# A change to a kernel

A Trainium2 kernel in Tile for eight cores. Each change is traced through the code before it is run; then its result is given, and at the end why.

## The inputs

From the reference program:

~~~python
kernel_name = 'mk_cond_resid_d2_seqx_r8_e40bfb'
~~~

The reference program's inputs, by name, type and shape, before any split over the cores:

~~~text
x: bfloat16 [8, 256, 128]
cond_256: bfloat16 [8, 32]
L0_cond_rms_w: bfloat16 [128]
L0_cond_wg_W: bfloat16 [128, 8]
L0_cond_wg_b: bfloat16 [8]
L0_cond_gg_W: bfloat16 [32, 8]
L0_cond_gg_b: bfloat16 [8]
L0_cond_W1: bfloat16 [8, 128, 256]
L0_cond_b1: bfloat16 [8, 256]
L0_cond_W2: bfloat16 [8, 256, 256]
L0_cond_b2: bfloat16 [8, 256]
L0_cond_W3: bfloat16 [8, 256, 128]
L0_cond_b3: bfloat16 [8, 128]
L1_cond_q_right: bfloat16 [4, 32]
L1_cond_spectral_gate: bfloat16 [1, 1, 1, 32]
~~~

## The kernel

This version passes the check below.

~~~python
import ml_dtypes
import numpy as np
import concourse.bass as bass
from concourse import mybir
F32 = mybir.dt.float32
BF = mybir.dt.bfloat16
ALU = mybir.AluOpType
ACTF = mybir.ActivationFunctionType
AX = mybir.AxisListType
ENG = mybir.EngineType
def input_shard_spec():
    return {"x": (("core_a", "core_b", "hbm"), None, None)}
SIGN_RIGHT = [[1, 1, 1, 1], [-1, 1, -1, 1], [-1, 1, 1, -1], [-1, -1, 1, 1]]
SIGN_LEFT = [[1, 1, 1, 1], [-1, 1, 1, -1], [-1, -1, 1, 1], [-1, 1, -1, 1]]
CONJ = [1, -1, -1, -1]
def _consts():
    c = np.zeros((128, 64), np.float32)
    for p in range(128):
        k, q = divmod(p, 32)
        c[p, q] = 1.0
        for j in range(4):
            i = j ^ k
            c[p, 32 + j * 4 + i] = SIGN_RIGHT[j][k] * CONJ[i]
            c[p, 48 + j * 4 + i] = SIGN_LEFT[k][j]
    return c
def kernel(tc, ins, outs):
    nc = tc.nc
    x, out = ins["x"], outs[0]
    cdram = nc.inline_tensor(_consts().astype(ml_dtypes.bfloat16), name="kconsts")
    with (
        tc.sbuf_pool(name="sb", bufs=1) as sb,
        tc.psum_pool(name="pz", bufs=6) as pz,
        tc.psum_pool(name="pm", bufs=1) as pm,
        tc.manual_schedule(engines={ENG.PE, ENG.DVE, ENG.Activation, ENG.SP, ENG.Pool}),
    ):
        W1 = ins["L0_cond_W1"][:, :, :].rearrange("e h m -> h e m")
        W2 = ins["L0_cond_W2"][:, :, :].rearrange("e (p k) n -> p e k n", k=2)
        W3 = ins["L0_cond_W3"][:, :, :].rearrange("e (p k) h -> p e k h", k=2)
        xs = sb.tile([128, 2, 128], BF, name="xs")
        cst = sb.tile([128, 64], BF, name="cst")
        small = sb.tile([128, 4, 32], BF, name="small")
        condc = sb.tile([128, 1], BF, name="condc")
        condT = sb.tile([32, 8], BF, name="condT")
        cwt = sb.tile([128, 256], BF, name="cwt")
        wg = sb.tile([128, 8], BF, name="wg")
        rms = sb.tile([128, 1], BF, name="rms")
        gw = sb.tile([128, 8], BF, name="gw")
        b1 = sb.tile([128, 256], BF, name="b1")
        b2 = sb.tile([128, 256], BF, name="b2")
        b3 = sb.tile([128, 128], BF, name="b3")
        ident = sb.tile([128, 128], BF, name="ident")
        zero = sb.tile([128, 512], BF, name="zero")
        eps = sb.tile([128, 2], F32, name="eps")
        w1t, w2t, w3t = {}, {}, {}
        def load(src, eng, store, lo, hi, shape, name):
            t = sb.tile([128, hi - lo] + shape, BF, name=f"{name}_{lo}")
            eng.dma_start(t[:], src[:, lo:hi])
            for e in range(lo, hi):
                store[e] = t[:, e - lo]
        nc.vector.memset(ident[:], 1.0)
        nc.vector.memset(zero[:], 0.0)
        nc.vector.memset(b1[:], 0.0)
        nc.vector.memset(b2[:], 0.0)
        nc.vector.memset(gw[:], 0.0)
        nc.vector.memset(b3[:], 0.0)
        nc.vector.memset(small[:], 0.0)
        nc.scalar.preload_act_table_set("natural_log_exp_and_others")
        nc.sync.dma_start(xs[:], x[0].rearrange("(s j) h -> s j h", j=2))
        load(W1, nc.sync, w1t, 0, 2, [256], "w1")
        nc.sync.dma_start(b1[0:8], ins["L0_cond_b1"][:, :])
        load(W1, nc.sync, w1t, 2, 4, [256], "w1")
        load(W2, nc.sync, w2t, 0, 1, [2, 256], "w2")
        load(W2, nc.sync, w2t, 1, 3, [2, 256], "w2")
        nc.sync.dma_start(condT[:], ins["cond_256"][:, :].rearrange("b q -> q b"))
        nc.sync.dma_start(gw[0:32], ins["L0_cond_gg_W"][:, :])
        load(W3, nc.sync, w3t, 0, 2, [2, 128], "w3")
        load(W1, nc.sync, w1t, 4, 6, [256], "w1")
        load(W2, nc.sync, w2t, 3, 5, [2, 256], "w2")
        load(W1, nc.sync, w1t, 6, 8, [256], "w1")
        nc.sync.dma_start(cst[:], cdram[:, :])
        load(W3, nc.sync, w3t, 2, 4, [2, 128], "w3")
        load(W2, nc.sync, w2t, 5, 6, [2, 256], "w2")
        load(W3, nc.sync, w3t, 4, 6, [2, 128], "w3")
        load(W2, nc.sync, w2t, 6, 7, [2, 256], "w2")
        load(W3, nc.sync, w3t, 6, 8, [2, 128], "w3")
        load(W2, nc.sync, w2t, 7, 8, [2, 256], "w2")
        nc.sync.dma_start(b3[0:8], ins["L0_cond_b3"][:, :])
        nc.vector.memset(eps[:, 0:1], 1e-6)
        nc.vector.memset(eps[:, 1:2], 1e-8)
        nc.vector.memset(condc[:], 0.0)
        nc.vector.memset(condc[32:34], 1.0)
        cwb = sb.tile([128, 2, 128], BF, name="cwb")
        nc.vector.memset(cwb[:], 0.0)
        x2 = [sb.tile([128, 2, 128], BF, name=f"x2_{hf}") for hf in range(2)]
        for hf in range(2):
            nc.vector.memset(x2[hf][:], 0.0)
        pid = nc.vector.partition_id()
        nc.gpsimd.dma_start(wg[:], ins["L0_cond_wg_W"][:, :])
        nc.gpsimd.affine_select(ident[:], ident[:], pattern=[[-1, 128]], compare_op=ALU.is_equal, fill=0.0, base=0, channel_multiplier=1)
        nc.gpsimd.dma_start(rms[:], ins["L0_cond_rms_w"][:].unsqueeze(1))
        nc.gpsimd.dma_start(gw[32:33], ins["L0_cond_gg_b"][:].unsqueeze(0))
        nc.gpsimd.dma_start(gw[33:34], ins["L0_cond_wg_b"][:].unsqueeze(0))
        nc.gpsimd.dma_start(b2[0:8], ins["L0_cond_b2"][:, :])
        nc.gpsimd.dma_start(small[0:8], ins["cond_256"][:, :].unsqueeze(1).broadcast_to([8, 4, 32]))
        nc.gpsimd.dma_start(small[8:12], ins["L1_cond_q_right"][:, :].unsqueeze(1).broadcast_to([4, 4, 32]))
        nc.gpsimd.dma_start(
            small[12:13],
            ins["L1_cond_spectral_gate"][:, :, :, :].rearrange("a b c q -> (a b c) q").unsqueeze(1).broadcast_to([1, 4, 32]),
        )
        warm = pz.tile([128, 512], F32, name="warm", tag="z")
        def spin(n, cols=256):
            for _ in range(n):
                nc.tensor.matmul(warm[:, 0:cols], zero[:, 0:128], zero[:, 0:cols], start=True, stop=True)
        def psum_misc(shape, dt, name, slot=0):
            return pm.tile(shape, dt, name=name, tag=f"misc{slot}")
        spin(7)
        xt = [sb.tile([128, 128], BF, name=f"xt{j}") for j in range(2)]
        for j in range(2):
            xt_ps = psum_misc([128, 128], BF, f"xt_ps{j}", j)
            nc.tensor.transpose(xt_ps[:], xs[:, j, :], ident[:])
            nc.vector.tensor_copy(xt[j][:], xt_ps[:])
        def bias_columns(src, name):
            if name == "b1t":
                ps = warm[:, 256:272].rearrange("p (j e) -> p j e", j=2)
            else:
                ps = psum_misc([128, 2, 8], F32, f"{name}_ps")[:]
            sv = src[:].rearrange("r (p j) -> r p j", j=2)
            for j in range(2):
                nc.tensor.matmul(ps[:, j, :], sv[:, :, j], ident[:, 0:8], start=True, stop=True)
            t = sb.tile([128, 2, 8], F32, name=name)
            nc.vector.tensor_copy(t[:], ps)
            return t
        spin(1)
        b1t = bias_columns(b1, "b1t")
        ss = sb.tile([128, 2], F32, name="ss")
        sq = [sb.tile([128, 128], BF, name=f"sq{j}") for j in range(2)]
        for j in range(2):
            nc.scalar.activation(sq[j][:], xs[:, j, :], ACTF.Square, accum_out=ss[:, j : j + 1])
        rr = sb.tile([128, 2], F32, name="rr")
        nc.scalar.activation(rr[:], ss[:], ACTF.Ln, scale=1.0 / 128, bias=eps[:, 0:1])
        nc.scalar.activation(rr[:], rr[:], ACTF.Exp, scale=-0.5)
        h1s, h2s, zs, acc = {}, {}, {}, {}
        def relu(eng, dst, src, bias):
            if eng == "A":
                nc.scalar.activation(dst, src, ACTF.Relu, bias=bias)
            else:
                (nc.vector if eng == "D" else nc.gpsimd).tensor_scalar(dst, src, bias, 0.0, ALU.add, ALU.max)
        def unit(e):
            return ident[:, e : e + 1].broadcast_to([128, 256])
        def L1(e, z=None):
            wv = w1t[e].rearrange("h (p j) -> h p j", j=2)
            z = z or pz.tile([128, 2, 256], F32, name=f"z1_{e}", tag="z")
            for j in range(2):
                for t in range(2):
                    nc.tensor.matmul(z[:, j, t * 128 : t * 128 + 128], wv[:, :, j], xt[t][:], start=True, stop=True)
            zs[1, e] = z
        def L2(e, bias_rhs=None, z=None, js=(0, 1)):
            wv = w2t[e].rearrange("m k (p j) -> m k p j", j=2)
            bv = b2[:].rearrange("r (p j) -> r p j", j=2)
            z = z or pz.tile([128, 2, 256], F32, name=f"z2_{e}", tag="z")
            for j in js:
                if bias_rhs is not None:
                    nc.tensor.matmul(z[:, j, :], bv[:, :, j], bias_rhs, start=True, stop=False)
                for k in range(2):
                    nc.tensor.matmul(z[:, j, :], wv[:, k, :, j], h1s[e][k], start=k == 0 and bias_rhs is None, stop=k == 1)
            zs[2, e] = z
        def evac(store, l, e, eng, biases):
            if biases is None:
                t = sb.tile([128, 2, 256], BF, name=f"h{l}_{e}")
                if eng == "A":
                    nc.scalar.activation(t[:], zs[l, e][:], ACTF.Relu)
                else:
                    nc.vector.tensor_scalar(t[:], zs[l, e][:], 0.0, None, ALU.max)
                store[e] = [t[:, j, :] for j in range(2)]
            else:
                store[e] = [sb.tile([128, 256], BF, name=f"h{l}_{e}_{j}")[:] for j in range(2)]
                for j in range(2):
                    relu(eng, store[e][j], zs[l, e][:, j, :], biases[:, j, e : e + 1])
        def R1(e, eng, plain=False, part=None):
            if part is None:
                evac(h1s, 1, e, eng, None if plain else b1t)
            else:
                evac_part(h1s, 1, e, eng, b1t, part)
        def evac_part(store, l, e, eng, biases, part):
            if part == 0:
                store[e] = [sb.tile([128, 256], BF, name=f"h{l}_{e}_{j}")[:] for j in range(2)]
            relu(eng, store[e][part], zs[l, e][:, part, :], biases[:, part, e : e + 1])
        def R2(e, eng, plain=False, part=None):
            if part is None:
                evac(h2s, 2, e, eng, None if plain else b2t)
            else:
                evac_part(h2s, 2, e, eng, b2t, part)
        def R2_scaled(e, w):
            t = sb.tile([128, 2, 256], BF, name=f"h2_{e}")
            scaled_relu(t[:], zs[2, e][:], w.unsqueeze(1).broadcast_to([128, 2, 256]))
            h2s[e] = [t[:, j, :] for j in range(2)]
        def scaled_relu(dst, src, w):
            nc.vector.scalar_tensor_tensor(dst, src, 0.0, w, ALU.max, ALU.mult)
        def L3(e, y=None):
            y = y or pz.tile([128, 2, 128], F32, name=f"y_{e}", tag="z")
            for j in range(2):
                for k in range(2):
                    nc.tensor.matmul(y[:, j, :], h2s[e][k][:, j * 128 : (j + 1) * 128], w3t[e][:, k, :], start=k == 0, stop=k == 1)
            zs[3, e] = y
        def ACC(e, last=False, prev_e=None):
            for j in range(2):
                a = sb.tile([128, 128], BF if last else F32, name=f"acc_{e}_{j}")
                prev = xs[:, j, :] if e == 0 else acc[e - 1 if prev_e is None else prev_e, j][:]
                nc.vector.scalar_tensor_tensor(a[:], zs[3, e][:, j, :], cw[:, j, e : e + 1], prev, ALU.mult, ALU.add)
                acc[e, j] = a
        wv0 = w1t[0].rearrange("h (p j) -> h p j", j=2)
        z0 = [pz.tile([128, 256], F32, name=f"z1_0_{j}", tag="z") for j in range(2)]
        for t in range(2):
            for j in range(2):
                nc.tensor.matmul(z0[j][:, t * 128 : t * 128 + 128], wv0[:, :, j], xt[t][:], start=True, stop=True)
        h1s[0] = []
        for j in range(2):
            h1s[0].append(sb.tile([128, 256], BF, name=f"h1_0_{j}")[:])
            relu("AD"[j], h1s[0][j], z0[j][:], b1t[:, j, 0:1])
        wgh = sb.tile([128, 2, 8], BF, name="wgh")
        wgf = sb.tile([128, 8], F32, name="wgf")
        nc.vector.tensor_tensor(wgh[:, 0, :], wg[:], rms[:].broadcast_to([128, 8]), ALU.mult)
        nc.vector.tensor_tensor(wgf[:], wg[:], rms[:].broadcast_to([128, 8]), ALU.mult)
        nc.vector.tensor_tensor(wgh[:, 1, :], wgf[:], wgh[:, 0, :], ALU.subtract)
        nc.vector.tensor_copy(condc[0:32], condT[:, bass.ds(pid, 1)])
        L1(1)
        R1(1, "A")
        L1(2)
        R1(2, "D")
        L1(3)
        R1(3, "A")
        L2(0)
        b2t = bias_columns(b2, "b2t")
        R2(0, "A")
        lg_ps = psum_misc([128, 3, 8], F32, "lg_ps", 1)
        lgb = sb.tile([128, 8], F32, name="lgb")
        for j in range(2):
            for l in range(2):
                nc.tensor.matmul(lg_ps[:, j, :], xt[j][:], wgh[:, l, :], start=l == 0, stop=l == 1)
        nc.tensor.matmul(lg_ps[:, 2, :], condc[:].broadcast_to([128, 128]), gw[:], start=True, stop=True)
        nc.vector.tensor_copy(lgb[:], lg_ps[:, 2, :])
        lt = sb.tile([128, 2, 8], F32, name="lt")
        for j in range(2):
            nc.vector.scalar_tensor_tensor(lt[:, j, :], lg_ps[:, j, :], rr[:, j : j + 1], lgb[:], ALU.mult, ALU.add)
        m8 = sb.tile([128, 2, 8], F32, name="m8")
        for j in range(2):
            nc.vector.max(m8[:, j, :], lt[:, j, :])
        ls = sb.tile([128, 2, 8], F32, name="ls")
        nc.vector.tensor_tensor(ls[:], lt[:], m8[:, :, 0:1].broadcast_to([128, 2, 8]), ALU.subtract)
        mk = sb.tile([128, 2, 8], F32, name="mk")
        nc.vector.tensor_tensor(mk[:], lt[:], m8[:, :, 1:2].broadcast_to([128, 2, 8]), ALU.is_ge)
        ex = sb.tile([128, 2, 8], F32, name="ex")
        L2(1)
        L1(4)
        R1(4, "A", part=0)
        nc.scalar.activation(ex[:], ls[:], ACTF.Exp)
        R1(4, "A", part=1)
        R2(1, "D", part=0)
        L2(2)
        L1(5)
        L3(0)
        se = sb.tile([128, 2], F32, name="se")
        nc.vector.reduce_sum(se[:], ex[:], axis=AX.X)
        nc.gpsimd.tensor_tensor(mk[:], mk[:], ex[:], ALU.mult)
        nc.vector.reciprocal(se[:], se[:])
        cw = sb.tile([128, 2, 8], F32, name="cw")
        for j in range(2):
            nc.vector.tensor_tensor(
                cwb[:, j, :].rearrange("p (n e) -> p n e", e=32)[:, :, 0:8],
                mk[:, j, :].unsqueeze(1).broadcast_to([128, 4, 8]),
                se[:, j : j + 1].unsqueeze(2).broadcast_to([128, 4, 8]),
                ALU.mult,
            )
        nc.vector.tensor_tensor(cw[:], mk[:], se[:].unsqueeze(2).broadcast_to([128, 2, 8]), ALU.mult)
        R2(1, "D", part=1)
        rep_ps = psum_misc([128, 13], F32, "rep_ps")
        nc.tensor.matmul(rep_ps[:], small[:].rearrange("r j q -> r (j q)"), ident[:, 0:13], start=True, stop=True)
        rep = sb.tile([128, 13], F32, name="rep")
        nc.scalar.copy(rep[:], rep_ps[:])
        sqr = sb.tile([128, 2, 8], F32, name="sqr")
        nrm = sb.tile([128, 2], F32, name="nrm")
        v = sb.tile([128, 2, 4, 4], F32, name="v")
        va = sb.tile([128, 2, 4], F32, name="va")
        mats = sb.tile([128, 2, 4, 32], BF, name="mats")
        rot = sb.tile([128, 128], BF, name="rot")
        nc.gpsimd.memset(sqr[:, 0, 4:8], 0.0)
        nc.gpsimd.tensor_tensor(sqr[:, 0, 0:4], rep[:, 8:12], rep[:, 8:12], ALU.mult)
        nc.gpsimd.tensor_tensor(sqr[:, 1, :], rep[:, 0:8], rep[:, 0:8], ALU.mult)
        for w in (4, 2):
            nc.gpsimd.tensor_tensor(sqr[:, :, 0:w], sqr[:, :, 0:w], sqr[:, :, w : 2 * w], ALU.add)
        nc.gpsimd.tensor_tensor(nrm[:].unsqueeze(2), sqr[:, :, 0:1], sqr[:, :, 1:2], ALU.add)
        for n, cols in ((0, slice(8, 12)), (1, slice(0, 4))):
            tab = cst[:, 32 + 16 * n : 48 + 16 * n].rearrange("p (j i) -> p j i", i=4)
            nc.gpsimd.tensor_tensor(v[:, n], tab, rep[:, cols].unsqueeze(1).broadcast_to([128, 4, 4]), ALU.mult)
        vv = v[:].rearrange("p n j i -> p (n j) i")
        nc.gpsimd.tensor_tensor(vv[:, :, 0:2], vv[:, :, 0:2], vv[:, :, 2:4], ALU.add)
        nc.gpsimd.tensor_tensor(va[:].rearrange("p n j -> p (n j)").unsqueeze(2), vv[:, :, 0:1], vv[:, :, 1:2], ALU.add)
        R2(2, "A")
        L2(3)
        ACC(0)
        R1(5, "A", part=0)
        y1 = pz.tile([128, 2, 128], F32, name="y_1", tag="z")
        L1(6)
        cwt_ps = psum_misc([128, 256], BF, "cwt_ps")
        z4 = psum_misc([128, 2, 256], F32, "z2_4", 1)
        L2(4, z=z4, js=(0,))
        def by_half(t, j):
            return t.rearrange("p (h j q) -> p h j q", h=2, j=2)[:, :, j, :]
        for j in range(2):
            nc.tensor.transpose(by_half(cwt_ps[:], j), cwb[:, j, :], ident[:])
        L2(4, z=z4, js=(1,))
        nc.scalar.copy(cwt[:], cwt_ps[:])
        R1(5, "A", part=1)
        nc.scalar.activation(nrm[:], nrm[:], ACTF.Ln, bias=eps[:, 1:2])
        nc.scalar.activation(nrm[:], nrm[:], ACTF.Exp, scale=-0.5)
        L3(1, y1)
        R1(6, "D")
        ACC(1)
        R2(3, "A")
        nc.gpsimd.tensor_tensor(nrm[:, 0:1], nrm[:, 0:1], rep[:, 12:13], ALU.mult)
        nc.gpsimd.tensor_tensor(va[:], va[:], nrm[:].unsqueeze(2).broadcast_to([128, 2, 4]), ALU.mult)
        for n in range(2):
            nc.gpsimd.tensor_tensor(
                mats[:, n],
                cst[:, 0:32].unsqueeze(1).broadcast_to([128, 4, 32]),
                va[:, n, :].unsqueeze(2).broadcast_to([128, 4, 32]),
                ALU.mult,
            )
        L3(2)
        L1(7)
        R1(7, "A")
        cws = sb.tile([128, 3, 256], BF, name="cws")
        for d in range(3):
            nc.vector.stream_shuffle(cws[:, d, :].bitcast(mybir.dt.uint32), cwt[:].bitcast(mybir.dt.uint32), [5 + d] * 32)
        R2(4, "A")
        def halves(t):
            return t.rearrange("p (j h q) -> p h j q", j=2, h=2)
        def L2_biased(z, e, src, bias=True):
            wv = w2t[e].rearrange("m k (p j) -> m k p j", j=2)
            bv = b2[:].rearrange("r (p j) -> r p j", j=2)
            n = z.shape[2]
            for j in range(2):
                if bias:
                    nc.tensor.matmul(z[:, j, :], bv[:, :, j], unit(e)[:, 0:n], start=True, stop=False)
                for k in range(2):
                    nc.tensor.matmul(z[:, j, :], wv[:, k, :, j], src(k), start=k == 0 and not bias, stop=k == 1)
        def L2_half(e, hf, pool=pz, tag="z", bias=True):
            z = pool.tile([128, 2, 128], F32, name=f"z2_{e}_{hf}", tag=tag)
            L2_biased(z[:], e, lambda k: halves(h1s[e][k])[:, hf], bias)
            zs[2, e, hf] = z[:]
        def R2_two_steps(e, hf):
            r = sb.tile([128, 2, 128], BF, name=f"r2_{e}_{hf}")
            for j in range(2):
                relu("A", r[:, j, :], zs[2, e, hf][:, j, :], b2t[:, j, e : e + 1])
            return r
        def scale(e, hf, r):
            t = sb.tile([128, 2, 128], BF, name=f"h2_{e}_{hf}")
            nc.vector.tensor_tensor(t[:], r[:], cws[:, e - 5, hf * 128 : hf * 128 + 128].unsqueeze(1).broadcast_to([128, 2, 128]), ALU.mult)
            h2s[e, hf] = t[:]
        def R2_half(e, hf):
            t = sb.tile([128, 2, 128], BF, name=f"h2_{e}_{hf}")
            scaled_relu(t[:], zs[2, e, hf], cws[:, e - 5, hf * 128 : hf * 128 + 128].unsqueeze(1).broadcast_to([128, 2, 128]))
            h2s[e, hf] = t[:]
        x2_ps = [None, None]
        def x2_terms(hf, e, last=False):
            for k in range(2):
                nc.tensor.matmul(x2_ps[hf][:], w3t[e][:, k, :], (h2s[e, hf][:, k, :] if (e, hf) != (7, 1) else h2_7[k][:]), start=False, stop=last and k == 1)
        def x2_first(hf):
            nc.tensor.matmul(x2_ps[hf][:], b3[:], cwt[:, hf * 128 : hf * 128 + 128], start=True, stop=False)
            for j in range(2):
                    nc.tensor.matmul(x2_ps[hf][:, j * 64 : j * 64 + 64], ys3[:, j, :], ident[:, hf * 64 : hf * 64 + 64], start=False, stop=False)
        def x2_ys(hf, last):
            for j, a in enumerate(ys):
                nc.tensor.matmul(x2_ps[hf][:, j * 64 : j * 64 + 64], a, ident[:, hf * 64 : hf * 64 + 64], start=False, stop=last and j == 1)
        mine = [sb.tile([128, 2, 128], BF, name=f"mine{hf}") for hf in range(2)]
        every = sb.tile([128, 8, 256], BF, name="every")
        rows = [slice(64 * hf, 64 * hf + 64) for hf in range(2)]
        def rotate(hf):
            for j in range(2):
                fin = pz.tile([128, 128], F32, name=f"fin_{j}_{hf}", tag="z")
                nc.tensor.matmul(fin[:], x2[hf][:, j, :], rot[:], start=True, stop=True)
                if j == 1:
                    nc.scalar.copy(mine[hf][rows[hf], j, :], fin[rows[hf]])
                else:
                    nc.vector.tensor_copy(mine[hf][rows[hf], j, :], fin[rows[hf]])
        def scaled_y(e):
            t = sb.tile([128, 2, 128], BF, name=f"ys{e}")
            for j in range(2):
                nc.scalar.activation(t[:, j, :], zs[3, e][:, j, :], ACTF.Copy, scale=cw[:, j, e : e + 1])
            return t
        L2_half(5, 0, pm, "misc0")
        L2_half(5, 1, bias=False)
        ACC(2)
        R2_half(5, 0)
        L2_half(6, 0)
        R2_half(6, 0)
        L3(3)
        ys3 = scaled_y(3)
        L2_half(6, 1)
        L2_half(7, 0)
        R2_half(7, 0)
        L3(4)
        ACC(4, last=True, prev_e=2)
        ys = [acc[4, j][:] for j in range(2)]
        r5 = R2_two_steps(5, 1)
        h51 = sb.tile([128, 2, 128], BF, name="h2_5_1")
        for j in range(2):
            nc.gpsimd.tensor_tensor(h51[:, j, :], r5[:, j, :], cws[:, 0, 128:256], ALU.mult)
        h2s[5, 1] = h51[:]
        rot_ps = psum_misc([128, 128], F32, "rot_ps")
        nc.tensor.matmul(rot_ps[:], mats[:, 0].rearrange("p j q -> p (j q)"), mats[:, 1].rearrange("p j q -> p (j q)"), start=True, stop=False)
        nc.tensor.matmul(rot_ps[:], ident[:], ident[:], start=False, stop=True)
        nc.scalar.copy(rot[:], rot_ps[:])
        wv7 = w2t[7].rearrange("m k (p j) -> m k p j", j=2)
        z7 = [pz.tile([128, 128], F32, name=f"z2_7_1_{j}", tag="z") for j in range(2)]
        h2_7 = [sb.tile([128, 128], BF, name=f"h2_7_1_{j}") for j in range(2)]
        def L2_last(j):
            nc.tensor.matmul(z7[j][:], b2[:].rearrange("r (p j) -> r p j", j=2)[:, :, j], unit(7)[:, 0:128], start=True, stop=False)
            for k in range(2):
                nc.tensor.matmul(z7[j][:], wv7[:, k, :, j], halves(h1s[7][k])[:, 1], start=False, stop=k == 1)
        x2_ps[0] = pz.tile([128, 128], F32, name="x2_ps0", tag="z")
        x2_first(0)
        x2_terms(0, 5)
        x2_terms(0, 6)
        x2_terms(0, 7)
        L2_last(0)
        x2_ys(0, True)
        nc.scalar.copy(x2[0][:, :, 0:64], x2_ps[0][:].rearrange("p (j q) -> p j q", j=2))
        L2_last(1)
        R2_half(6, 1)
        for j in range(2):
            scaled_relu(h2_7[j][:], z7[j][:], cws[:, 2, 128:256])
        x2_ps[1] = pz.tile([128, 128], F32, name="x2_ps1", tag="z")
        x2_first(1)
        x2_ys(1, False)
        rotate(0)
        x2_terms(1, 6)
        x2_terms(1, 5)
        x2_terms(1, 7, last=True)
        nc.scalar.copy(x2[1][:, :, 64:128], x2_ps[1][:].rearrange("p (j q) -> p j q", j=2))
        rotate(1)
        ov = out[:, :, :].rearrange("c (p j) h -> p c (j h)", j=2)
        pieces = [(n // 2, slice(32 * n, 32 * n + 32)) for n in range(4)]
        with tc.collective(replica_groups=[list(range(8))], shared_outs=[every[r] for _, r in pieces], sems=4) as cc:
            for n, (hf, r) in enumerate(pieces):
                cc.remote_dma_broadcast_einops(every[r], mine[hf][r].rearrange("p j h -> p (j h)"), remote_sem=cc.sems[n], repeat="R p f -> S p R f")
            for n, (_, r) in enumerate(pieces):
                cc.wait_inc(cc.sems[n], 16, acquire=[every[r]])
        for _, r in pieces:
            nc.sync.dma_start(ov[r], every[r])
~~~

## The check

Each version is built for the chip and then run in the instruction-level simulator with its race detector on. The run must end, and the outputs must be finite and agree with the reference within bounds. A version can fail by a data race, a semaphore race, a deadlock, NaN or inf, wrong values, a read of memory that it has not written, or a refusal by the build. The simulator fills memory that was never written with NaN and refuses most reads of bytes that still belong to an earlier tile. Tile gives a tile its slot at its first write; tiles of one tag take their slots in the order in which the code first writes them, while other ready work may be reordered; a deadlock over slots is found when the kernel is built.

## Change 1, to the kernel above

~~~diff
--- before.py
+++ after.py
@@ -50,7 +50,7 @@
         b3 = sb.tile([128, 128], BF, name="b3")
         ident = sb.tile([128, 128], BF, name="ident")
         zero = sb.tile([128, 512], BF, name="zero")
-        eps = sb.tile([128, 2], F32, name="eps")
+        eps = sb.tile([128, 1], F32, name="eps")
         w1t, w2t, w3t = {}, {}, {}
         def load(src, eng, store, lo, hi, shape, name):
             t = sb.tile([128, hi - lo] + shape, BF, name=f"{name}_{lo}")
@@ -86,7 +86,6 @@
         load(W2, nc.sync, w2t, 7, 8, [2, 256], "w2")
         nc.sync.dma_start(b3[0:8], ins["L0_cond_b3"][:, :])
         nc.vector.memset(eps[:, 0:1], 1e-6)
-        nc.vector.memset(eps[:, 1:2], 1e-8)
         nc.vector.memset(condc[:], 0.0)
         nc.vector.memset(condc[32:34], 1.0)
         cwb = sb.tile([128, 2, 128], BF, name="cwb")
@@ -263,6 +262,7 @@
         nc.vector.reduce_sum(se[:], ex[:], axis=AX.X)
         nc.gpsimd.tensor_tensor(mk[:], mk[:], ex[:], ALU.mult)
         nc.vector.reciprocal(se[:], se[:])
+        R2(1, "D", part=1)
         cw = sb.tile([128, 2, 8], F32, name="cw")
         for j in range(2):
             nc.vector.tensor_tensor(
@@ -272,7 +272,6 @@
                 ALU.mult,
             )
         nc.vector.tensor_tensor(cw[:], mk[:], se[:].unsqueeze(2).broadcast_to([128, 2, 8]), ALU.mult)
-        R2(1, "D", part=1)
         rep_ps = psum_misc([128, 13], F32, "rep_ps")
         nc.tensor.matmul(rep_ps[:], small[:].rearrange("r j q -> r (j q)"), ident[:, 0:13], start=True, stop=True)
         rep = sb.tile([128, 13], F32, name="rep")
@@ -289,6 +288,7 @@
         for w in (4, 2):
             nc.gpsimd.tensor_tensor(sqr[:, :, 0:w], sqr[:, :, 0:w], sqr[:, :, w : 2 * w], ALU.add)
         nc.gpsimd.tensor_tensor(nrm[:].unsqueeze(2), sqr[:, :, 0:1], sqr[:, :, 1:2], ALU.add)
+        nc.gpsimd.tensor_scalar(nrm[:], nrm[:], 1e-8, -0.5, ALU.add, ALU.pow)
         for n, cols in ((0, slice(8, 12)), (1, slice(0, 4))):
             tab = cst[:, 32 + 16 * n : 48 + 16 * n].rearrange("p (j i) -> p j i", i=4)
             nc.gpsimd.tensor_tensor(v[:, n], tab, rep[:, cols].unsqueeze(1).broadcast_to([128, 4, 4]), ALU.mult)
@@ -306,14 +306,12 @@
         L2(4, z=z4, js=(0,))
         def by_half(t, j):
             return t.rearrange("p (h j q) -> p h j q", h=2, j=2)[:, :, j, :]
+        L3(1, y1)
         for j in range(2):
             nc.tensor.transpose(by_half(cwt_ps[:], j), cwb[:, j, :], ident[:])
         L2(4, z=z4, js=(1,))
         nc.scalar.copy(cwt[:], cwt_ps[:])
         R1(5, "A", part=1)
-        nc.scalar.activation(nrm[:], nrm[:], ACTF.Ln, bias=eps[:, 1:2])
-        nc.scalar.activation(nrm[:], nrm[:], ACTF.Exp, scale=-0.5)
-        L3(1, y1)
         R1(6, "D")
         ACC(1)
         R2(3, "A")
@@ -367,11 +365,9 @@
                 nc.tensor.matmul(x2_ps[hf][:], w3t[e][:, k, :], (h2s[e, hf][:, k, :] if (e, hf) != (7, 1) else h2_7[k][:]), start=False, stop=last and k == 1)
         def x2_first(hf):
             nc.tensor.matmul(x2_ps[hf][:], b3[:], cwt[:, hf * 128 : hf * 128 + 128], start=True, stop=False)
-            for j in range(2):
-                    nc.tensor.matmul(x2_ps[hf][:, j * 64 : j * 64 + 64], ys3[:, j, :], ident[:, hf * 64 : hf * 64 + 64], start=False, stop=False)
-        def x2_ys(hf, last):
-            for j, a in enumerate(ys):
-                nc.tensor.matmul(x2_ps[hf][:, j * 64 : j * 64 + 64], a, ident[:, hf * 64 : hf * 64 + 64], start=False, stop=last and j == 1)
+        def x2_y(hf, y, last=False):
+            for j in range(2):
+                nc.tensor.matmul(x2_ps[hf][:, j * 64 : j * 64 + 64], y[j], ident[:, hf * 64 : hf * 64 + 64], start=False, stop=last and j == 1)
         mine = [sb.tile([128, 2, 128], BF, name=f"mine{hf}") for hf in range(2)]
         every = sb.tile([128, 8, 256], BF, name="every")
         rows = [slice(64 * hf, 64 * hf + 64) for hf in range(2)]
@@ -387,10 +383,18 @@
             t = sb.tile([128, 2, 128], BF, name=f"ys{e}")
             for j in range(2):
                 nc.scalar.activation(t[:, j, :], zs[3, e][:, j, :], ACTF.Copy, scale=cw[:, j, e : e + 1])
-            return t
+            return [t[:, j, :] for j in range(2)]
+        wv7 = w2t[7].rearrange("m k (p j) -> m k p j", j=2)
+        z7 = [pz.tile([128, 128], F32, name=f"z2_7_1_{j}", tag="z") for j in range(2)]
+        h2_7 = [sb.tile([128, 128], BF, name=f"h2_7_1_{j}") for j in range(2)]
+        def L2_last(j):
+            nc.tensor.matmul(z7[j][:], b2[:].rearrange("r (p j) -> r p j", j=2)[:, :, j], unit(7)[:, 0:128], start=True, stop=False)
+            for k in range(2):
+                nc.tensor.matmul(z7[j][:], wv7[:, k, :, j], halves(h1s[7][k])[:, 1], start=False, stop=k == 1)
         L2_half(5, 0, pm, "misc0")
-        L2_half(5, 1, bias=False)
-        ACC(2)
+        L2_half(5, 1)
+        ACC(2, last=True)
+        ys2 = [acc[2, j][:] for j in range(2)]
         R2_half(5, 0)
         L2_half(6, 0)
         R2_half(6, 0)
@@ -399,44 +403,36 @@
         L2_half(6, 1)
         L2_half(7, 0)
         R2_half(7, 0)
-        L3(4)
-        ACC(4, last=True, prev_e=2)
-        ys = [acc[4, j][:] for j in range(2)]
-        r5 = R2_two_steps(5, 1)
-        h51 = sb.tile([128, 2, 128], BF, name="h2_5_1")
-        for j in range(2):
-            nc.gpsimd.tensor_tensor(h51[:, j, :], r5[:, j, :], cws[:, 0, 128:256], ALU.mult)
-        h2s[5, 1] = h51[:]
-        rot_ps = psum_misc([128, 128], F32, "rot_ps")
+        rot_ps = psum_misc([128, 128], F32, "rot_ps", 1)
         nc.tensor.matmul(rot_ps[:], mats[:, 0].rearrange("p j q -> p (j q)"), mats[:, 1].rearrange("p j q -> p (j q)"), start=True, stop=False)
         nc.tensor.matmul(rot_ps[:], ident[:], ident[:], start=False, stop=True)
         nc.scalar.copy(rot[:], rot_ps[:])
-        wv7 = w2t[7].rearrange("m k (p j) -> m k p j", j=2)
-        z7 = [pz.tile([128, 128], F32, name=f"z2_7_1_{j}", tag="z") for j in range(2)]
-        h2_7 = [sb.tile([128, 128], BF, name=f"h2_7_1_{j}") for j in range(2)]
-        def L2_last(j):
-            nc.tensor.matmul(z7[j][:], b2[:].rearrange("r (p j) -> r p j", j=2)[:, :, j], unit(7)[:, 0:128], start=True, stop=False)
-            for k in range(2):
-                nc.tensor.matmul(z7[j][:], wv7[:, k, :, j], halves(h1s[7][k])[:, 1], start=False, stop=k == 1)
+        L3(4)
+        ys4 = scaled_y(4)
+        L2_last(0)
+        L2_last(1)
         x2_ps[0] = pz.tile([128, 128], F32, name="x2_ps0", tag="z")
         x2_first(0)
+        x2_y(0, ys2)
         x2_terms(0, 5)
+        x2_y(0, ys3)
         x2_terms(0, 6)
         x2_terms(0, 7)
-        L2_last(0)
-        x2_ys(0, True)
+        x2_y(0, ys4, True)
         nc.scalar.copy(x2[0][:, :, 0:64], x2_ps[0][:].rearrange("p (j q) -> p j q", j=2))
-        L2_last(1)
         R2_half(6, 1)
         for j in range(2):
             scaled_relu(h2_7[j][:], z7[j][:], cws[:, 2, 128:256])
+        R2_half(5, 1)
         x2_ps[1] = pz.tile([128, 128], F32, name="x2_ps1", tag="z")
         x2_first(1)
-        x2_ys(1, False)
+        x2_y(1, ys2)
+        x2_y(1, ys3)
+        x2_y(1, ys4)
+        x2_terms(1, 6)
+        x2_terms(1, 7)
         rotate(0)
-        x2_terms(1, 6)
-        x2_terms(1, 5)
-        x2_terms(1, 7, last=True)
+        x2_terms(1, 5, last=True)
         nc.scalar.copy(x2[1][:, :, 64:128], x2_ps[1][:].rearrange("p (j q) -> p j q", j=2))
         rotate(1)
         ov = out[:, :, :].rearrange("c (p j) h -> p c (j h)", j=2)
~~~

### Trace

1. The hunks, in order.
   - `eps` shrinks from `[128, 2]` to `[128, 1]`, and its `1e-8` memset goes.
   - `R2(1, "D", part=1)` moves on DVE to just after `reciprocal(se)`, ahead of the `cwb` and `cw` products.
   - A Pool `tensor_scalar(nrm, nrm, 1e-8, -0.5, add, pow)` is added, and two ACT instructions (Ln, Exp on `nrm`) go.
   - `L3(1, y1)` moves on PE ahead of the `cwt_ps` transposes.
   - `x2_first` loses its `ys3` terms; `x2_ys` becomes `x2_y(hf, y, last)`.
   - `scaled_y` returns a list; the `z7`, `h2_7` and `L2_last` definitions move up.
   - `L2_half(5, 1)` gains its bias; `ACC(2)` becomes `last=True`; `ys2` is new.
   - The two-step `r5`/`h51` path goes; `rot_ps` moves to tag `misc1`, ahead of `L3(4)`; `ACC(4)` becomes `scaled_y(4)`.
   - Both `L2_last` calls come before `x2_ps[0]`; `R2_half(5, 1)` joins DVE; the `x2_ps[1]` terms are reordered.

2. `eps`. Does a reader of column 1 survive? The only other reader is `bias=eps[:, 0:1]` in the Ln for `rr`; the reader `eps[:, 1:2]` is deleted with the `nrm` Ln. Column 0 is still memset. Closed.

3. The `pow`. Who writes `nrm` before it? `tensor_tensor(nrm[:].unsqueeze(2), sqr[:, :, 0:1], sqr[:, :, 1:2], ALU.add)` writes both columns on all 128 partitions. `nrm` is SBUF, so Pool may touch it. Both operands of the two ops are immediates. The base is a sum of squares plus 1e-8, positive, so a power of -0.5 is finite and equals exp(-0.5 ln(nrm+1e-8)), which is what the two ACT instructions made. The value is then multiplied by `rep[:, 12:13]` and into `va`, as before. The Trainium skill's GPSIMD page warns that consecutive Pool instructions do not order different cores against each other; here each partition is written and read by the same core, and Tile tracks the dependency anyway. Whether Pool accepts `ALU.pow` in this form the Trainium skill does not say; no printed line refuses it. This stays as the residual risk.

4. `R2(1, part=1)` earlier. Its inputs are `zs[2, 1]` and `b2t`, both produced before. It writes `h2s[1][1]`, allocated in part 0. Nothing between the two positions reads that tile. On DVE it waits only for PE's `L2(1)`, already required by part 0. Closed.

5. `L3(1, y1)` earlier: can PE wait for something that waits for a later PE instruction? It needs `h2s[1]`, from DVE; ahead of that half on DVE are `reduce_sum(ex)` and `reciprocal`, which need ACT's Exp of `ls`, before any transpose. It also needs a slot for `y_1`. Tag `z` in first-write order: warm 1, z0 2 and 3, z1_1 to z1_3 4–6, z2_0 7, z2_1 8, z1_4 9, z2_2 10, z1_5 11, y_0 12, z2_3 13, z1_6 14, y_1 15. Now ACT's `R1(5, part=1)` stands behind `copy(cwt, cwt_ps)`, which needs the transposes after `L3(1)`. So z1_5 and z2_3 (read by `R2(3, "A")` later still) cannot be freed before y_1 is written. z1_6 may be live too. The others free independently: z2_2 by `R2(2, "A")`, y_0 by `ACC(0)`, z1_4 by `R1(4)`. Three of six slots are held at most. No cycle.

6. Misc tags. `misc1` sequence: xt_ps1, lg_ps, z4, rot_ps. `rot_ps` needs z4 freed by `R2(4, "A")`, which is earlier on ACT and depends on `L2(4)`, earlier on PE. `misc0`: cwt_ps is freed by `copy(cwt)`, then z2_5_0. `rot_ps` matmuls wait for Pool's `mats`, which depends on `rep` and `cst`, not on later PE work. Closed.

7. Late `z` slots. y_2 16, z1_7 17, z2_5_1 18, z2_6_0 19, y_3 20, z2_6_1 21, z2_7_0 22, y_4 23, z7_0 24, z7_1 25, x2_ps0 26, x2_ps1 27, then four `fin` tiles. z2_5_1 is now held until `R2_half(5, 1)`, the last of the late DVE group, and z2_6_1 until `R2_half(6, 1)`. Does z7_0 find a slot? Held: 18 and 21. 19, 20 and 22 go by `R2_half(6, 0)`, `scaled_y(3)` and `R2_half(7, 0)`; 23 by `scaled_y(4)`. Slots come from a free pool, so z7_0 need not take tile 18's slot. A strict rotation would put 24 onto 18, whose reader follows the readers of 24, and that would be a cycle; allocation takes any free slot, so it does not arise.
   At x2_ps0 the held tiles are 18, 21, 24, 25, so it makes five. x2_ps1 makes six, and needs only that 23 and earlier are free. The `fin` tiles then take slots from 18, 21, 24, 25 and 26, whose DVE and ACT readers need no later PE work. Exactly full, with no cycle.

8. x2 sums, half 0. `x2_first` has `start=True` over all 128 columns with `b3`; every later matmul has `start=False`, so the slices accumulate onto set bits. Terms: ys2, expert 5, ys3, 6, 7, ys4. `acc[2]` is x + y0 + y1 + y2 scaled, from `prev = acc[1, j]`, now BF16; ys3 and ys4 carry experts 3 and 4. Formerly `ACC(4, prev_e=2)` gave acc2 + y4. The total is the same, with slightly different rounding.
   Half 1: b3, ys2, ys3, ys4, 6, 7, 5. All eight experts once. `rotate(0)` between writes other banks and does not clear x2_ps1's bits.

9. Expert 5, half 1. Is its bias lost with `R2_two_steps`? `L2_half(5, 1)` now uses the default `bias=True`, so PE adds b2 through `unit(5)[:, 0:128]`. `R2_half(5, 1)` then does relu and multiplication by `cws[:, 0, 128:256]`, the same weights. It sets `h2s[5, 1]` before `x2_terms(1, 5, last=True)`. Expert 7 reads `h2_7`, written by `scaled_relu` before. Closed.

10. Names and shapes. `y[j]` is `[128, 128]` with `ident[:, 64 columns]`, output `[128, 64]`: fits. `halves`, `unit`, `h1s[7]` exist before the moved `L2_last`. `ys2` is set from `acc[2, j]` after `ACC(2)`. No remaining use of `ys`, `x2_ys` or `h51`. ACT order is scaled_y(3), rot copy, scaled_y(4), x2[0] copy; each needs only earlier PE work. `rot` is written before `rotate(0)`. The collective is untouched.

11. Weighing. The riskiest points are slot pressure at x2_ps1, closed by `scaled_y(4)` freeing y_4 and `R2_half(7, 0)` freeing z2_7_0 under free-pool allocation, and the legality of `pow` on Pool, which no line contradicts. Arithmetic and ordering hold. A pass is forecast; a build refusal or slot deadlock is the remaining doubt.

Verdict before the run: it passes the check (chance of passing: 77 in 100).

### Result

The version was refused by the build.

~~~text
AssertionError: tensor_scalar on nc.gpsimd: op0=add and op1=pow must each be one of bypass, add, subtract, mult, max, min, is_equal, is_gt, is_ge, is_le, is_lt, the Pool engine's TENSOR_SCALAR op set (neuron-cc: NCC_IXCG966 "Instruction engine check failed (Pool)"; a bit-vector op pair is a Vector-engine-only form there, NCC_IBIR766). not_equal and the bit-vector ops run on nc.vector.tensor_scalar; divide, pow, mod and abs_max on neither engine's tensor_scalar
~~~

## Trying a fix

The message refuses `tensor_scalar` on `nc.gpsimd` with op0=add and op1=pow: `pow` is outside Pool's listed set, and it places `pow` on neither engine's `tensor_scalar`. The only such call is the added `nc.gpsimd.tensor_scalar(nrm[:], nrm[:], 1e-8, -0.5, ALU.add, ALU.pow)`; step 3 left its legality open. Moving it to `nc.vector` would be refused as well. A repair has to supply (nrm + 1e-8)^-0.5 after the Pool sum into `nrm` and before Pool multiplies it by `rep[:, 12:13]`. The Ln and Exp pair on ScalarE does this and lies in the table set already loaded. Its Ln reads `eps[:, 1:2]`, so the second column and its 1e-8 memset must return too. No other printed call uses `pow`. `L3(1, y1)` and every other move stay.

~~~diff
--- before.py
+++ after.py
@@ -51,5 +51,5 @@
         ident = sb.tile([128, 128], BF, name="ident")
         zero = sb.tile([128, 512], BF, name="zero")
-        eps = sb.tile([128, 1], F32, name="eps")
+        eps = sb.tile([128, 2], F32, name="eps")
         w1t, w2t, w3t = {}, {}, {}
         def load(src, eng, store, lo, hi, shape, name):
@@ -87,4 +87,5 @@
         nc.sync.dma_start(b3[0:8], ins["L0_cond_b3"][:, :])
         nc.vector.memset(eps[:, 0:1], 1e-6)
+        nc.vector.memset(eps[:, 1:2], 1e-8)
         nc.vector.memset(condc[:], 0.0)
         nc.vector.memset(condc[32:34], 1.0)
@@ -289,5 +290,4 @@
             nc.gpsimd.tensor_tensor(sqr[:, :, 0:w], sqr[:, :, 0:w], sqr[:, :, w : 2 * w], ALU.add)
         nc.gpsimd.tensor_tensor(nrm[:].unsqueeze(2), sqr[:, :, 0:1], sqr[:, :, 1:2], ALU.add)
-        nc.gpsimd.tensor_scalar(nrm[:], nrm[:], 1e-8, -0.5, ALU.add, ALU.pow)
         for n, cols in ((0, slice(8, 12)), (1, slice(0, 4))):
             tab = cst[:, 32 + 16 * n : 48 + 16 * n].rearrange("p (j i) -> p j i", i=4)
@@ -313,4 +313,6 @@
         nc.scalar.copy(cwt[:], cwt_ps[:])
         R1(5, "A", part=1)
+        nc.scalar.activation(nrm[:], nrm[:], ACTF.Ln, bias=eps[:, 1:2])
+        nc.scalar.activation(nrm[:], nrm[:], ACTF.Exp, scale=-0.5)
         R1(6, "D")
         ACC(1)
~~~

The refused instruction is gone, and its replacement stood in the passing kernel. The Ln waits for Pool, whose sum needs only `rep`, copied earlier on ACT, so no cycle arises. Pool reads `nrm` again only after the Exp. The refusal may have hidden a slot deadlock: the earlier `L3(1, y1)` finds three `z` slots held, and `x2_ps1` makes six of six, with all older readers free to run. A pass is likely, with slot pressure the main doubt. Chance of passing: 87 in 100.

The patched version passed the check.

The run confirms the cause and shows no second fault; the patched version was not run on a chip. The patch cures the fault by restoring the ACT pair, and so gives up the removal of the `nrm` work from ACT and the smaller `eps`. The other hunks of the change stay. The forecast's "needs only `rep`" is too narrow: on Pool's in-order queue the sum also stands behind the `mk` product, which needs `ex`; that too is ready earlier.

## Why change 1 failed

The deciding rule comes from the message: each of the two operators of a `tensor_scalar` has to be in the set that its engine accepts. The passing kernel was protected because it formed this power on ACT, as `ACTF.Ln` with the 1e-8 bias followed by `ACTF.Exp` with `scale=-0.5`. The build stops at the refused line, before anything is simulated.

On a chip. The build refuses this version, so no program exists and nothing reaches a chip.

The trace in hindsight. Step 3 stood on the right line and did not close it: it left it as "the residual risk", since "no printed line refuses it", and step 11 repeated "which no line contradicts". The forecast of a pass gave the absence of a printed refusal too much weight, though step 11 kept a build refusal as a doubt. The printed code could have strengthened that doubt: `pow` occurs nowhere in the passing kernel, whose executed Pool arithmetic is all `tensor_tensor` with `ALU.mult` or `ALU.add`, and which spent two ACT instructions on this power. That shows the operator to be untested there; the exact allowed set appears only in the message.

Step 5 says "before any transpose", which is too wide: the `xt_ps` transposes come earlier, and only the `cwt_ps` ones are meant. Its slot order recounts correctly, as does step 7's. The slot-deadlock doubt named in step 11 was not met: the patched version keeps that order of first writes and passed.

To carry over. When a change folds an ACT function into a `tensor_scalar`, check each of its two operators against that engine's accepted set; per the message, `pow` is in neither Pool's nor the Vector engine's, and here the Ln and Exp pair on ACT supplies the power.
